# A change to a kernel

A Trainium2 kernel in raw Bass. Each change is traced through the code before it is run; then its result is given, and at the end why.

## The inputs

From the reference program:

~~~python
kernel_name = 'mk_prb_d2_jaxref_r8_9a049a'
~~~

The reference program's inputs, by name, type and shape:

~~~text
L0_attn_u: float32 [2, 2048, 128]
L0_attn_w_in: float32 [384, 128]
L0_attn_b_in: float32 [384]
L0_attn_conv_w: float32 [384, 3]
L0_attn_conv_b: float32 [384]
L0_attn_w1: float32 [64, 33]
L0_attn_b1: float32 [64]
L0_attn_w2: float32 [256, 64]
L0_attn_b2: float32 [256]
L0_attn_filt_bias: float32 [2, 128]
L0_attn_filt_decay: float32 [2, 128]
L0_attn_w_out: float32 [128, 128]
L0_attn_b_out: float32 [128]
L0_ffn_router_w: float32 [128, 8]
L0_ffn_router_bias: float32 []
L0_ffn_gate_w: float32 [8, 128, 64]
L0_ffn_up_w: float32 [8, 128, 64]
L0_ffn_down_w: float32 [8, 64, 128]
L0_ffn_s_gate_w: float32 [128, 256]
L0_ffn_s_up_w: float32 [128, 256]
L0_ffn_s_down_w: float32 [256, 128]
L1_attn_wq: float32 [128, 128]
L1_attn_bq: float32 [128]
L1_attn_wk: float32 [128, 128]
L1_attn_bk: float32 [128]
L1_attn_wv: float32 [128, 128]
L1_attn_bv: float32 [128]
L1_attn_wo: float32 [128, 128]
L1_attn_bo: float32 [128]
L1_ffn_W_A: float32 [8, 64, 128]
L1_ffn_W_B: float32 [8, 256, 64]
L1_ffn_W_up: float32 [8, 256, 128]
L1_ffn_W_down: float32 [8, 128, 256]
~~~

## The kernel

This version passes the check below. Parts that the changes do not touch are left out, as marked.

~~~python
import math
import numpy as np
import concourse.bass as bass
from concourse import mybir
from contextlib import ExitStack
F32 = mybir.dt.float32
ALU = mybir.AluOpType
ACT = mybir.ActivationFunctionType
AX = mybir.AxisListType
P = 128
B, L, D = 2, 2048, 128
NI = L // P
T = B * NI
TOK = B * L
CH = 512
NCH = TOK // CH
TPC = CH // P
OD = 3 * D
K1 = 2 * NI
NK = K1 // 2 + 1
EMB, FH = 33, 64
E0, I0, IS = 8, 64, 256
M0 = E0 * I0 // P
N0 = M0 + IS // P
E1, R1, F1W = 8, 64, 256
# ... lines 26 to 32 stand in the diff
PI2_LO = 2 * math.pi - PI2_HI
PI_IN = 3.1415925
def hyena_moe_program(nc, x, w_inT, conv_w, conv_b, b_in, peT, w1T, b1, w2b, fdec, fbias, w_outT, b_out,
                      rout_w, rout_b, gate0, up0, down0, wq, wkv, bkv, bq, wo, bo, w_a, w_b, w_up, w_dn,
                      dft_f, dft_i, dft_b, idft_b, negt, ident, before, heads, expert_of, edges,
                      out):
    wexp = [nc.dram_tensor(f"expert_weights_{n}", (T, 8, P), F32, kind="Internal").ap() for n in range(2)]
    ctx = ExitStack()
    with ctx:
        words = [0]
        arena = ctx.enter_context(nc.sbuf_tensor("arena", [P, 53000], F32))
        def region(n):
            at = words[0]
            words[0] += n
            assert words[0] <= 53000, words[0]
            return at
        def view(at, *dims, parts=P):
            n = int(np.prod(dims))
            v = arena[0:parts, at:at + n]
            if len(dims) == 1:
                return v
            names = "abcd"[:len(dims)]
            return v.rearrange("p (%s) -> p %s" % (" ".join(names), " ".join(names)),
                               **{c: d for c, d in zip(names, dims)})
        IDENT = view(region(P), P)
# ... lines 58 to 61 left out
        HEADS = view(region(P), P)
        EXPOF = view(region(E1 * PAIRS), PAIRS, E1)
        EDGES = view(region(2), 2)
        ROUTB = view(region(1), 1)
        B1 = view(region(1), 1, parts=FH)
        BQ = view(region(1), 1)
        BO = view(region(1), 1)
        BOUT = view(region(D), D)
        ROUTW = view(region(E0), E0)
# ... lines 71 to 77 stand in the diff
        rV = region(T * D)
        rH = region(NK * 2 * 2 * D)
        rA = region(K1 * 2 * D + 8)
        rY = region(4096)
        rF = region(NK * 3 * P)
        rI = region(NK * 3 * P)
        X = view(rX, T, D)
        G = view(rG, T, 2, D)
        V = view(rV, T, D)
        VG = view(rV, B * 16, NI, 8)
# ... lines 88 to 93 left out
        FT = view(rY, 2, CH)
# ... lines 95 to 98 left out
        WRES = view(rH + 4096, 3, OD)
        RBIAS = view(rH + 4096 + 3 * OD, 3, OD)
        CWB = view(rH + 4096 + 6 * OD, 3, OD)
        BINB = view(rH + 4096 + 9 * OD, OD)
        CBB = view(rH + 4096 + 10 * OD, OD)
        WIN = view(rH + 3712, OD)
# ... lines 105 to 124 left out
        WOUT = view(small + 6 * D + FH, D)
# ... lines 126 to 131 left out
        VT = view(rY + 3072, 2, CH)
        assert rY + 4096 == rF
        XNR = view(rY + 2048, 2, TPC, D)
        KVS = view(rH, 3, 2, 2 * P + 1)
        KEX = view(rH + 1544, 3, 2, P)
        KVB = view(rH + 2400, B, P)
        KSB = view(rH + 2656, B, P)
        KSC = view(rH + 2912, B, 1)
        XNT1 = view(rG, TOK)
# ... lines 141 to 145 left out
        LOG1, SCO1, COR1, RNK1 = (view(q0 + 32 * n, TPC, 8) for n in range(4))
# ... lines 147 to 157 left out
        WKV = view(rW + 6784, 2 * P)
        WO = view(rW + 7040, P)
        BKV = view(rW + 7168, 2 * P)
# ... lines 161 to 166 left out
        PS = [ctx.enter_context(nc.psum_tensor(f"bank{n}", [P, CH], F32)) for n in range(8)]
        def bank(n, *dims, at=0):
            n_words = int(np.prod(dims))
            v = PS[n][:, at:at + n_words]
            names = "abcd"[:len(dims)]
            return v if len(dims) == 1 else v.rearrange(
                "p (%s) -> p %s" % (" ".join(names), " ".join(names)), **{c: d for c, d in zip(names, dims)})
# ... lines 174 to 179 stand in the diff
        ld_w0 = sem("ld_w0")
        ld_filt = sem("ld_filt")
# ... lines 182 to 184 left out
        ld_w1 = sem("ld_w1")
# ... lines 186 to 189 left out
        half_set = sem("half_set")
# ... lines 191 to 198 left out
        rt_exp = sem("rt_exp")
        rt_w = sem("rt_w")
# ... lines 201 to 207 stand in the diff
        res_out = sem("res_out")
        bout_in = sem("bout_in")
# ... lines 210 to 228 left out
        ft_in = sem("ft_in")
# ... lines 230 to 239 left out
        gated = sem("gated")
        vt_mm = sem("vt_mm")
        vt_in = sem("vt_in")
        o_mm = sem("o_mm")
        o_added = sem("o_added")
        ln1_var = sem("ln1_var")
        ln1_rstd = sem("ln1_rstd")
        ln1_xn = sem("ln1_xn")
        xnt1_mm = sem("xnt1_mm")
        xnt1_in = sem("xnt1_in")
        log1_in = sem("log1_in")
        sqrt1 = sem("sqrt1")
# ... lines 252 to 258 left out
        one_set = sem("one_set")
        kv_mm = sem("kv_mm")
        kv_bias = sem("kv_bias")
        k_min = sem("k_min")
        k_exp = sem("k_exp")
        k_fm = sem("k_fm")
        kvs_mm = sem("kvs_mm")
        kv_mask = sem("kv_mask")
# ... lines 267 to 281 left out
        weighted1 = sem("weighted1")
        down1_mm = sem("down1_mm")
# ... lines 284 to 293 stand in the diff
            return A[:, :, s:s + n, :].rearrange("p g s c -> p s g c")
        def h_blocks(j):
# ... lines 296 to 298 left out
        def add_down(dve, ck):
            dve.wait_ge(down_mm, N0 * (ck + 1))
            xs = X[:, TPC * ck:TPC * (ck + 1), :]
            nc.vector.tensor_tensor(out=xs, in0=bank(4 + ck % 2, TPC, D), in1=xs, op=ALU.add).then_inc(x_added, 1)
        outv = out.rearrange("b (i a) c -> a (b i) c", a=P)
        def store(sp, ck):
            sp.wait_ge(y_sum, ck + 1)
            sp.dma_start(outv[:, TPC * ck:TPC * (ck + 1), :], ST1[:, ck % 2]).then_inc(st_out[ck % 2], 16)
# ... lines 307 to 324 stand in the diff
                sp.dma_start(dst, src).then_inc(ld_const, 16)
            for dst, src in ((W1S, w1T), (W2S, w2b), (FDB, fdec.partition_broadcast(P)),
                             (FBB, fbias.partition_broadcast(P)), (WOUT, w_outT)):
                sp.dma_start(dst, src).then_inc(ld_filt, 16)
            sp.dma_start(PET, peT).then_inc(ld_pe, 16)
            sp.wait_ge(lnt_done, NCH)
            for dst, src in ((GW0, gate0), (UW0, up0), (DW0, down0)):
                sp.dma_start(dst, src).then_inc(ld_w0, 16)
            sp.dma_start(MF, dft_f).then_inc(ld_dft, 16)
            sp.wait_ge(rt_out, 2)
            sp.dma_start(wexp[0].rearrange("(n t) e a -> (t e) n a", n=2), WTT).then_inc(st_wexp, 16)
            sp.wait_ge(st_wexp, 16)
            sp.dma_start(MI, dft_i).then_inc(ld_idft, 16)
            for ck in range(NCH):
                for m in range(M0):
                    if ck:
                        sp.wait_ge(weighted, M0 * (ck - 1) + m + 1)
                    for e2 in range(2):
                        src = wexp[0][TPC * ck:TPC * (ck + 1), 2 * m + e2, :]
                        sp.dma_start(WB0[64 * e2:64 * e2 + 64, m, :].rearrange("p (t a) -> p t a", a=P),
                                     src.partition_broadcast(64)).then_inc(ld_wexp0[m], 16)
            sp.wait_ge(i1_mm, 2 * NK)
            sp.wait_ge(wb_zero, 1)
            for e in range(E1):
                h0 = 64 * (e % 2)
                sp.dma_start(WB1[h0:h0 + 64, 2 * e:2 * e + 2, :], w_b[e]).then_inc(ld_w1, 16)
            for dst, src in ((WA1, w_a), (UP1, w_up), (DN1, w_dn), (WQ, wq), (WKV, wkv), (WO, wo),
                             (BKV, bkv.partition_broadcast(P))):
                sp.dma_start(dst, src).then_inc(ld_w1, 16)
            for ck in range(NCH):
                sp.wait_ge(wt1_in, ck + 1)
                sp.dma_start(wexp[1][TPC * ck:TPC * (ck + 1)].rearrange("t e a -> (t e) a"), WTT1)\
                  .then_inc(st_wexp1, 16)
                sp.wait_ge(st_wexp1, 16 * (ck + 1))
                for e in range(E1):
                    if ck:
                        sp.wait_ge(weighted1, M1 * (ck - 1) + 2 * e + 2)
# ... lines 362 to 368 left out
            sp.wait_ge(st_out[0], 16 * NCH // 2)
            sp.wait_ge(st_out[1], 16 * NCH // 2)
        @block.gpsimd
        def _(pool):
            done = [0]
            def link(ins):
                done[0] += 1
                ins.then_inc(pool_chain, 1)
                pool.wait_ge(pool_chain, done[0])
            for dst, src in ((WIN, w_inT), (CWB, conv_w.rearrange("k o -> (k o)").partition_broadcast(P)
# ... lines 379 to 393 stand in the diff
            link(nc.gpsimd.tensor_tensor(out=RBIAS[:, 0, :], in0=RBIAS[:, 0, :], in1=CWB[:, 2, :], op=ALU.add))
            link(nc.gpsimd.tensor_tensor(out=RBIAS[:, 0, :], in0=RBIAS[:, 0, :], in1=CBB, op=ALU.add))
            for n, d in ((1, 0), (2, 2)):
                link(nc.gpsimd.tensor_scalar(out=CWB[:, d, :], in0=CWB[:, d, :], scalar1=EDGES[:, n - 1:n],
# ... lines 398 to 404 stand in the diff
                                              in1=BOUT.unsqueeze(1).broadcast_to((P, TPC, D)), op=ALU.add)
            ins.then_inc(bout_in, 1)
            for ck in range(NCH):
                for m in range(M0):
# ... lines 409 to 411 left out
                    nc.gpsimd.tensor_tensor(out=AM0[:, n % 3, :], in0=AM0[:, n % 3, :], in1=WB0[:, m, :],
                                            op=ALU.mult).then_inc(weighted, 1)
            for j in range(NI // 2):
                pool.wait_ge(h_dec, j + 1)
                hv = h_blocks(j)
                nc.gpsimd.tensor_tensor(out=hv, in0=hv, in1=FBB.rearrange("p (g c) -> p g c", c=8).unsqueeze(1)
                                        .broadcast_to((P, 2, 2 * D // 8, 8)),
                                        op=ALU.add).then_inc(h_ready, 1)
            for c in range(2):
                for k in range(NK):
# ... lines 422 to 428 left out
                    nc.gpsimd.tensor_tensor(out=YS[:, s, 1, :], in0=T1[:, s, 1, :], in1=T2[:, s, 0, :],
                                            op=ALU.add).then_inc(y_in, 1)
# ... lines 431 to 454 stand in the diff
                act.wait_ge(lnt_done, j + 1)
                nc.scalar.activation(XNT[:, 1 + CH * j:1 + CH * (j + 1)], PS[j % 4][:, :], ACT.Copy)\
# ... lines 457 to 474 left out
            def block_copies(t):
                def ft(j):
                    J = 8 * t + j
                    act.wait_ge(f0_mm, J + 1)
                    if J >= 2:
# ... lines 480 to 486 stand in the diff
                    nc.scalar.activation(a_slot(2 * j + 1), a_bank(K), ACT.Copy).then_inc(a_in[1], 1)
                ft(0)
# ... lines 489 to 493 left out
            for k in range(1, NK, 2):
                act.wait_ge(f2_mm, k + 1)
                nc.scalar.activation(H[:, k], bank(k % 3, 2, 2 * D), ACT.Copy).then_inc(spec_act, 1)
            for c in range(2):
                block_copies(c + 1)
                for k in range(NK):
# ... lines 500 to 502 left out
                    nc.scalar.activation(a_rows(s, n), bank(3 + q % 3, n, 2 * D // 4, 4), ACT.Copy).then_inc(z_in, 1)
                for p in range(16):
                    q = 16 * c + p
                    act.wait_ge(i2_mm, q + 1)
# ... lines 507 to 530 stand in the diff
                if ck:
                    act.wait_ge(y_mm, ck)
                nc.scalar.activation(OT1, PS[4 + ck % 2][:, :], ACT.Identity, bias=BO).then_inc(ot_in, 1)
            for ck in range(NCH):
                for m in range(M1):
# ... lines 536 to 540 left out
                    if ck and m == 2:
                        finish(ck - 1)
# ... lines 543 to 553 stand in the diff
                            act.wait_ge(nd_mm, ck)
                        nc.scalar.activation(QPS, PS[6][:, :], ACT.Relu, bias=BQ).then_inc(q_relu, 1)
# ... lines 556 to 558 left out
        def _(dve):
            done = [0]
            def link(ins):
                done[0] += 1
                ins.then_inc(dve_chain, 1)
                dve.wait_ge(dve_chain, done[0])
            def stats(t0, n):
                for t in range(t0, t0 + n):
                    ins = nc.vector.bn_stats(out=STAT[:, t, :], in_=X[:, t, :])
                link(ins)
                for t in range(t0, t0 + n):
                    ins = nc.vector.bn_aggr(out=MV[:, t, :], in_=STAT[:, t, :])
                link(ins)
                return nc.vector.tensor_scalar(out=RSTD[:, t0:t0 + n], in0=MV[:, t0:t0 + n, 1], scalar1=EPS,
                                               scalar2=None, op0=ALU.add)
            def normed(t, dst):
                return nc.vector.tensor_scalar(out=dst, in0=X[:, t, :], scalar1=MV[:, t, 0:1],
                                               scalar2=RSTD[:, t:t + 1], op0=ALU.subtract, op1=ALU.mult)
# ... lines 577 to 592 left out
            def normalise(dst, src, red, inv, tiny, n):
                link(nc.vector.tensor_reduce(out=red, in_=src, axis=AX.X, op=ALU.add))
                if tiny:
                    link(nc.vector.tensor_scalar(out=red, in0=red, scalar1=tiny, scalar2=None, op0=ALU.add))
                link(nc.vector.reciprocal(inv, red))
# ... lines 598 to 604 stand in the diff
                    stats(8 * q, 8).then_inc(ln_var, 1)
                if q:
                    dve.wait_ge(ln_rstd, q)
                    for t in range(8 * (q - 1), 8 * q):
                        ins = normed(t, XN[:, t, :])
                    ins.then_inc(ln_xn, 1)
                if q >= 2:
                    j = 2 * (q - 2)
                    dve.wait_ge(lnt_done, j + 1)
# ... lines 614 to 620 stand in the diff
            nc.vector.tensor_copy(SHIFT[:, 1, 0:P - 1], XNT[:, L - P + 2:L + 1]).then_inc(edge_set, 1)
            dve.wait_ge(rt_logit, 1)
# ... lines 623 to 628 stand in the diff
                    link(normalise(WGT3, SCO, RED, RED2, None, T))
                    link(nc.vector.tensor_copy(SCO, WGT3))
                    link(nc.vector.tensor_scalar(out=COR, in0=SCO, scalar1=ROUTB, scalar2=None, op0=ALU.add))
                vj, ve = pairs_of(COR, T)
# ... lines 633 to 645 left out
                if t == 18:
                    normalise(WGT3, COR, RED, RED2, 1e-20, T).then_inc(rt_w, 1)
# ... lines 648 to 655 left out
                nc.vector.tensor_tensor(out=VG[:, 16 * (t // NI):16 * (t // NI) + 16, t % NI, :],
                                        in0=bank(t % 4, 16, 8, at=2 * D),
                                        in1=RBIAS[:, kind, 2 * D:OD].rearrange("p (g c) -> p g c", c=8),
                                        op=ALU.add).then_inc(res_out, 1)
            dve.wait_ge(bout_in, 1)
            for ck in range(NCH):
                for m in range(N0):
# ... lines 663 to 667 left out
                    nc.vector.tensor_tensor(out=AM0[:, n % 3, :], in0=PS[2 + n % 2][:, :], in1=SG0[:, n % 2, :],
                                            op=ALU.mult).then_inc(mult_done, 1)
# ... lines 670 to 699 left out
            dve.wait_ge(dec_exp, 1 + NI)
            for j in range(NI // 2):
                dve.wait_ge(h_mm, j + 1)
                nc.vector.tensor_tensor(out=h_blocks(j), in0=bank(4 + j % 4, 2, 2 * D // 8, 8),
                                        in1=DEC[:, 2 * j:2 * j + 2, :].rearrange("p i (g c) -> p i g c", c=8),
                                        op=ALU.mult).then_inc(h_dec, 1)
            def block_copies(t):
                for j in range(8):
                    K = 16 * t + 2 * j
                    dve.wait_ge(f1_mm, K + 1)
                    nc.vector.tensor_copy(a_slot(2 * j), a_bank(K)).then_inc(a_in[0], 1)
            block_copies(0)
            for k in range(0, NK, 2):
                dve.wait_ge(f2_mm, k + 1)
                nc.vector.tensor_copy(H[:, k], bank(k % 3, 2, 2 * D)).then_inc(spec_dve, 1)
            for c in range(2):
# ... lines 716 to 719 left out
                for k in range(NK):
# ... lines 721 to 724 left out
                    xs = bank(q % 3, 2, B, D)
                    for part, dst in ((0, T1), (1, T2)):
                        h = H[:, k, part, D * c:D * (c + 1)].unsqueeze(1).unsqueeze(1).broadcast_to((P, 2, B, D))
                        ins = nc.vector.tensor_tensor(out=dst[:, q % 2].rearrange("p r (b c) -> p r b c", b=B),
                                                      in0=xs, in1=h, op=ALU.mult)
                    ins.then_inc(prod_in, 1)
                for r in range(8):
# ... lines 732 to 735 left out
                    if c:
                        dst = V[:, NI * b:NI * (b + 1), c0:c0 + 32].rearrange("p i (g s) -> p g i s", s=4)
                        nc.vector.tensor_tensor(out=dst, in0=bank(R % 4, 8, NI, 4), in1=gate, op=ALU.mult)\
                          .then_inc(gated, 1)
                        continue
                    for h in range(2):
                        dst = VG[:, 16 * b + 4 * (r % 4):16 * b + 4 * (r % 4) + 4, :, 4 * h:4 * h + 4]
# ... lines 743 to 785 stand in the diff
                    dve.wait_ge(sc_mm, ck)
                g = GH[:, ck % 2, m, :]
                nc.vector.tensor_tensor(out=SQ1[:, m, :], in0=g, in1=g, op=ALU.mult).then_inc(sq_in, 1)
            def router_rank(ck):
                dve.wait_ge(sc_mm, ck + 1)
                nc.vector.tensor_copy(LOG1, bank(7, TPC, 8)).then_inc(log1_in, 1)
                dve.wait_ge(log1_in, ck + 1)
                rank_ties(LOG1, CMP1[0], TPC)
                rank_larger(LOG1, *CMP1, TPC)
            def router_sub(ck):
                chosen(CMP1[0], RNK1, 2)
                dve.wait_ge(sqrt1, ck + 1)
                link(nc.vector.tensor_reduce(out=RED11, in_=SCO1, axis=AX.X, op=ALU.max))
                nc.vector.tensor_tensor(out=SCO1, in0=SCO1, in1=per_tile(RED11, TPC), op=ALU.subtract)\
                  .then_inc(sub1, 1)
            def router_weights(ck):
                dve.wait_ge(exp1, ck + 1)
                link(nc.vector.tensor_tensor(out=COR1, in0=RNK1, in1=SCO1, op=ALU.mult))
                normalise(WGT13, COR1, RED11, RED12, None, TPC).then_inc(w1_in, 1)
            def weights_out(ck):
                dve.wait_ge(wt1_mm, ck + 1)
# ... lines 807 to 818 stand in the diff
                    dve.wait_ge(st_out[ck % 2], 16 * (ck // 2))
                nc.vector.tensor_tensor(out=ST1[:, ck % 2], in0=bank(6, TPC, D),
                                        in1=X[:, TPC * ck:TPC * (ck + 1), :], op=ALU.add).then_inc(y_sum, 1)
            for ck in range(NCH):
                for m in range(M1):
# ... lines 824 to 828 left out
                    nc.vector.tensor_tensor(out=AM1[:, n % 3, :], in0=PS[2 + n % 2][:, :], in1=SG1[:, n % 2, :],
                                            op=ALU.mult).then_inc(mult1, 1)
                    if ck and m == Y_AT:
                        finish(ck - 1)
                    if ck + 1 < NCH:
# ... lines 834 to 839 left out
                        if m == SC_AT + 3:
                            router_weights(ck + 1)
                        if m == WT_AT:
                            weights_out(ck + 1)
                    if m == Q_AT:
# ... lines 845 to 851 stand in the diff
                        dve.wait_ge(nd_mm, ck + 1)
                        link(nc.vector.tensor_scalar(out=DEN, in0=PS[7][:, :], scalar1=1e-6, scalar2=None,
                                                     op0=ALU.add))
                        for h in range(2):
                            hs = slice(CH // 2 * h, CH // 2 * (h + 1))
                            ins = nc.vector.reciprocal(DEN[:, hs], DEN[:, hs])
                        link(ins)
                        if ck:
                            dve.wait_ge(wo_mm, ck)
                        nc.vector.tensor_tensor(out=ATT, in0=PS[6][:, :], in1=DEN, op=ALU.mult).then_inc(att_in, 1)
            finish(NCH - 1)
# ... lines 863 to 869 stand in the diff
                if j >= 4:
                    pe.wait_ge(lnt_act if j % 2 else lnt_dve, (j - 4) // 2 + 1)
                for t in range(TPC):
                    ins = nc.tensor.transpose(PS[j % 4][:, P * t:P * (t + 1)], XN[:, TPC * j + t, :], IDENT)
# ... lines 874 to 883 stand in the diff
                    pe.wait_ge(rt_w, 1)
                    for n in range(2):
                        nc.tensor.transpose(PS[6 + n][:, 0:P], WGT[:, P * n:P * (n + 1)], IDENT).then_inc(rt_tr, 1)
# ... lines 887 to 897 left out
            pe.wait_ge(res_out, T)
# ... lines 899 to 910 left out
            for n in range(NCH * N0 + 2):
                if n < NCH * N0:
# ... lines 913 to 916 left out
                    mm(PS[n % 2][:, :], GW0[:, m, :], xc, start=True, stop=True).then_inc(g_mm, 1)
                    if n >= 2:
                        pe.wait_ge(mult_done, n - 1)
                    mm(PS[2 + n % 2][:, :], UW0[:, m, :], xc, start=True, stop=True).then_inc(u_mm, 1)
# ... lines 921 to 937 left out
            for j in range(NI // 2):
                if j >= 4:
                    pe.wait_ge(h_dec, j - 3)
                for i in range(2):
                    t = 2 * j + i
                    ins = mm(PS[4 + j % 4][:, 2 * D * i:2 * D * (i + 1)], SINT[:, P * t:P * (t + 1)], W2S,
                             start=True, stop=True)
                ins.then_inc(h_mm, 1)
# ... lines 946 to 967 stand in the diff
                for j in range(8):
                    if j < 7:
# ... lines 970 to 990 left out
            pe.wait_ge(h_ready, NI // 2)
            pe.wait_ge(h_dec, NI // 2)
# ... lines 993 to 1001 left out
            for c in range(2):
# ... lines 1003 to 1016 left out
                for p in range(18):
# ... lines 1018 to 1024 left out
                    if p >= 2:
# ... lines 1026 to 1028 left out
                        if q % 2 == 0 and R >= 4:
                            pe.wait_ge(gated, R - 3)
                        for n in range(4):
# ... lines 1032 to 1083 stand in the diff
                elif ck == 1:
                    pe.wait_ge(wt1_in, 1)
                elif ck:
                    pe.wait_ge(y_sum if m else att_in, ck - 1)
                mm(PS[7 - m % 2][:, :], WA1[:, m, :], XNT1[:, CH * ck:CH * (ck + 1)], start=True, stop=True)\
                  .then_inc(gh_mm, 1)
            def norms(ck):
                pe.wait_ge(gh_in, PAIRS * ck + 3)
                pe.wait_ge(sq_in, PAIRS * (ck + 1))
                for t in range(TPC):
                    for m in range(PAIRS):
                        ins = mm(bank(7, TPC, 8)[:, t, :], SQ1[:, m, P * t:P * (t + 1)], EXPOF[:, m, :],
                                 start=(m == 0), stop=(m == PAIRS - 1))
                ins.then_inc(sc_mm, 1)
# ... lines 1098 to 1107 stand in the diff
                    pe.wait_ge(ot_in, ck - 1)
                pe.wait_ge(weighted1, n + 1)
                mm(PS[4 + ck % 2][:, :], DN1[:, m, :], AM1[:, n % 3, :], start=(m == 0), stop=False)\
                  .then_inc(down1_mm, 1)
                if m == M1 - 1:
                    pe.wait_ge(att_in, ck + 1)
                    mm(PS[4 + ck % 2][:, :], WO, ATT, start=False, stop=True).then_inc(wo_mm, 1)
            def back(ck):
                pe.wait_ge(ot_in, ck + 1)
# ... lines 1117 to 1123 stand in the diff
                    xc = XNT1[:, CH * ck:CH * (ck + 1)]
                    if n >= 2:
                        pe.wait_ge(silu1, n - 1)
                    mm(PS[n % 2][:, :], WB1[:, m, :], GH[:, ck % 2, m // 4, :], start=True, stop=True)\
# ... lines 1128 to 1130 left out
                    mm(PS[2 + n % 2][:, :], UP1[:, m, :], xc, start=True, stop=True).then_inc(u1_mm, 1)
# ... lines 1132 to 1142 left out
                if ck < NCH:
                    if m == Q_AT:
                        pe.wait_ge(gh_in, PAIRS * min(ck + 2, NCH))
                        mm(PS[6][:, :], WQ, xc, start=True, stop=True).then_inc(q_mm, 1)
                    if m == ND_AT:
# ... lines 1148 to 1151 left out
                        mm(PS[7][:, :], KSB[:, b, :], QPS, start=True, stop=True).then_inc(nd_mm, 1)
# ... lines 1153 to 1181 left out
    before = np.broadcast_to((np.arange(8)[None, :] < np.arange(8)[:, None]), (P, 8, 8))
# ... lines 1183 to 1226 left out
~~~

## The check

Each version is built for the chip and then run in the instruction-level simulator with its race detector on. The run must end, and the outputs must be finite and agree with the reference within bounds. A version can fail by a data race, a semaphore race, a deadlock, NaN or inf, wrong values, a read of memory that it has not written, or a refusal by the build. The simulator fills memory that was never written with NaN and refuses most reads of bytes that still belong to an earlier tile. The race detector takes semaphore waits and drains, with what follows from them, as order. Queue order serves between TensorE's matmuls and transposes, except in the row-tile case below; on another engine it does not order a compute instruction's write after an earlier compute instruction's read, whatever the distance. It also counts as data races, when nothing orders them, two engines on one PSUM bank and 32-partition quadrant, reads included; two matmuls from different row tiles of one tiling mode into one bank and quadrant; and two Pool instructions in which different Q7 cores both read or both write the same 16 partitions, the cores being counted from each operand's start partition. A wait on an engine's compute instruction covers its earlier compute instructions. Most reads of SBUF or PSUM bytes last written under another tensor's name are refused, padding included.

## Change 1, to the kernel above

~~~diff
--- before.py
+++ after.py
@@ -26,7 +26,8 @@
 M1 = E1 * F1W // P
 PAIRS = E1 // 2
 EPS = 1e-5
-Y_AT, GH_AT, SC_AT, Q_AT, WT_AT, ND_AT = 3, 4, 8, 9, 12, 13
+Y_AT, GH_AT, SC_AT, Q_AT, WT_AT, ND_AT = 3, 4, 8, 10, 12, 13
+PREP_AT = 9
 Z_AT, SIN_AT = 4, 30
 MAGIC = 12582912.0
 PI2_HI = 6.28125
@@ -71,7 +72,8 @@
         MV = view(region(2 * T), T, 2)
         RSTD = view(region(T), T)
         STAT = view(region(6 * T), T, 6)
-        HALF = view(region(T), T)
+        HALF = view(region(8), 8)
+        ROOT = view(region(TPC * 8), TPC, 8)
         SHIFT = view(region(2 * P), 2, P)
         rX = region(T * D)
         rG = region(T * 2 * D)
@@ -174,6 +176,7 @@
         def sem(name):
             return ctx.enter_context(nc.semaphore(name))
         ld_const = sem("ld_const")
+        ld_ident = sem("ld_ident")
         wo_mm = sem("wo_mm")
         ld_x = [sem(f"ld_x{n}") for n in range(4)]
         ld_res = sem("ld_res")
@@ -201,7 +204,6 @@
         rt_tr = sem("rt_tr")
         rt_out = sem("rt_out")
         dve_chain = sem("dve_chain")
-        res_w = sem("res_w")
         pool_chain = sem("pool_chain")
         edge_set = sem("edge_set")
         res_mm = sem("res_mm")
@@ -284,10 +286,11 @@
         ot_in = sem("ot_in")
         y_mm = sem("y_mm")
         y_sum = sem("y_sum")
-        N_CONST = 14 * 16
+        N_CONST = 13 * 16
         block = ctx.enter_context(nc.Block())
+        F1_BANKS = (4, 5, 0, 1)
         def a_bank(K):
-            return PS[2 + K % 4][:, :]
+            return PS[F1_BANKS[K % 4]][:, :]
         def a_slot(n):
             return arena[:, rA + CH * n:rA + CH * (n + 1)]
         def a_rows(s, n):
@@ -307,18 +310,19 @@
         def gate_copy(act, ck, m):
             act.wait_ge(gh_mm, PAIRS * ck + m + 1)
             nc.scalar.activation(GH[:, ck % 2, m, :], PS[7 - m % 2][:, :], ACT.Copy).then_inc(gh_in, 1)
-        def router_sqrt(act, ck):
-            act.wait_ge(log1_in, ck + 1)
-            nc.scalar.activation(SCO1, LOG1, ACT.Sqrt).then_inc(sqrt1, 1)
+        def router_root(pool, ck):
+            pool.wait_ge(log1_in, ck + 1)
+            nc.gpsimd.tensor_tensor(out=SCO1, in0=LOG1, in1=ROOT, op=ALU.pow).then_inc(sqrt1, 1)
         def router_exp(act, ck):
             act.wait_ge(sub1, ck + 1)
             nc.scalar.activation(SCO1, SCO1, ACT.Exp).then_inc(exp1, 1)
         @block.sync
         def _(sp):
             xv = x.rearrange("b (i a) c -> a (b i) c", a=P)
+            sp.dma_start(IDENT, ident).then_inc(ld_ident, 16)
             for n in range(4):
                 sp.dma_start(X[:, 8 * n:8 * n + 8, :], xv[:, 8 * n:8 * n + 8, :]).then_inc(ld_x[n], 16)
-            for dst, src in ((IDENT, ident), (ROUTW, rout_w), (ROUTB, rout_b.partition_broadcast(P)),
+            for dst, src in ((ROUTW, rout_w), (ROUTB, rout_b.partition_broadcast(P)),
                              (BEFORE, before), (EDGES, edges), (BOUT, b_out.partition_broadcast(P)), (DFTB, dft_b),
                              (IDFTB, idft_b), (NEGT, negt), (HEADS, heads), (EXPOF, expert_of), (B1, b1), (BQ, bq),
                              (BO, bo)):
@@ -379,15 +383,17 @@
                                             .rearrange("p (k o) -> p k o", k=3)),
                              (BINB, b_in.partition_broadcast(P)), (CBB, conv_b.partition_broadcast(P))):
                 pool.dma_start(dst, src).then_inc(ld_res, 16)
+            nc.gpsimd.memset(SHIFT[:, :, :], 0.0).then_inc(half_set, 1)
             nc.gpsimd.memset(HALF, -0.5).then_inc(half_set, 1)
+            nc.gpsimd.memset(ROOT, 0.5).then_inc(half_set, 1)
+            pool.wait_ge(ld_res, 64)
+            for d in range(3):
+                link(nc.gpsimd.tensor_tensor(out=WRES[:, d, :], in0=WIN, in1=CWB[:, d, :], op=ALU.mult))
             for n in range(4):
                 pool.wait_ge(ln_var, n + 1)
                 rs = RSTD[:, 8 * n:8 * n + 8]
                 nc.gpsimd.tensor_tensor(out=rs, in0=rs, in1=HALF[:, 0:8], op=ALU.pow).then_inc(ln_rstd, 1)
-            pool.wait_ge(ld_res, 64)
             pool.wait_ge(ld_const, N_CONST)
-            for d in range(3):
-                link(nc.gpsimd.tensor_tensor(out=WRES[:, d, :], in0=WIN, in1=CWB[:, d, :], op=ALU.mult))
             for d in range(3):
                 link(nc.gpsimd.tensor_tensor(out=CWB[:, d, :], in0=BINB, in1=CWB[:, d, :], op=ALU.mult))
             link(nc.gpsimd.tensor_tensor(out=RBIAS[:, 0, :], in0=CWB[:, 0, :], in1=CWB[:, 1, :], op=ALU.add))
@@ -398,7 +404,6 @@
                                              scalar2=None, op0=ALU.mult))
                 link(nc.gpsimd.tensor_tensor(out=RBIAS[:, n, :], in0=RBIAS[:, 0, :], in1=CWB[:, d, :],
                                              op=ALU.subtract))
-            nc.gpsimd.memset(SHIFT[:, :, :], 0.0).then_inc(res_w, 1)
             pool.wait_ge(ln_xn, 4)
             for n in range(NCH):
                 ins = nc.gpsimd.tensor_tensor(out=X[:, TPC * n:TPC * (n + 1), :], in0=X[:, TPC * n:TPC * (n + 1), :],
@@ -431,24 +436,36 @@
             pool.wait_ge(i1_mm, 2 * NK)
             nc.gpsimd.memset(WB1[:, :, :], 0.0).then_inc(wb_zero, 1)
             nc.gpsimd.memset(KVS[:, :, :, 2 * P:2 * P + 1], 1.0).then_inc(one_set, 1)
-            for s_ in range(NCH + 4):
-                if s_ < NCH:
-                    pool.wait_ge(ln1_var, s_ + 1)
-                    rs = RSTD[:, TPC * s_:TPC * (s_ + 1)]
+            for st in range(PREP_AT + 5):
+                if st < NCH:
+                    pool.wait_ge(ln1_var, st + 1)
+                    rs = RSTD[:, TPC * st:TPC * (st + 1)]
                     nc.gpsimd.tensor_tensor(out=rs, in0=rs, in1=HALF[:, 0:TPC], op=ALU.pow).then_inc(ln1_rstd, 1)
-                if s_ >= 4:
-                    for j in (2 * (s_ - 4), 2 * (s_ - 4) + 1):
+                if 5 <= st < NCH + 5:
+                    for j in (2 * (st - 5), 2 * (st - 5) + 1):
+                        pool.wait_ge(k_exp, j + 1)
+                        k = KVS[:, j % 3, :, 0:P]
+                        nc.gpsimd.tensor_tensor(out=k, in0=k, in1=KEX[:, j % 3], op=ALU.add).then_inc(k_fm, 1)
+                if 4 <= st < NCH + 4:
+                    for j in (2 * (st - 4), 2 * (st - 4) + 1):
                         pool.wait_ge(kv_bias, j + 1)
                         if j >= 3:
                             pool.wait_ge(k_fm, j - 2)
                         nc.gpsimd.tensor_scalar(out=KEX[:, j % 3], in0=KVS[:, j % 3, :, 0:P], scalar1=0.0,
                                                 scalar2=None, op0=ALU.min).then_inc(k_min, 1)
-            for n in range(NCH * M1):
+                if st == PREP_AT + 3:
+                    router_root(pool, 0)
+            def multiply(n):
                 ck, m = divmod(n, M1)
                 pool.wait_ge(mult1, n + 1)
                 pool.wait_ge(ld_wexp1[m // 2], 16 * (ck + 1))
                 nc.gpsimd.tensor_tensor(out=AM1[:, n % 3, :], in0=AM1[:, n % 3, :], in1=WBC1[:, m // 2, :],
                                         op=ALU.mult).then_inc(weighted1, 1)
+            for n in range(NCH * M1):
+                ck, m = divmod(n, M1)
+                multiply(n)
+                if m == SC_AT + 1 and ck + 1 < NCH:
+                    router_root(pool, ck + 1)
         @block.scalar
         def _(act):
             for j in range(1, NCH, 2):
@@ -480,7 +497,7 @@
                         act.wait_ge(f1_mm, 2 * (J - 1))
                     if t and j < 2:
                         act.wait_ge(i3_mm, 16 * (t - 1))
-                    nc.scalar.activation(FT[:, J % 2, :], PS[J % 2][:, :], ACT.Copy).then_inc(ft_in, 1)
+                    nc.scalar.activation(FT[:, J % 2, :], PS[6 + J % 2][:, :], ACT.Copy).then_inc(ft_in, 1)
                 def a(j):
                     K = 16 * t + 2 * j + 1
                     act.wait_ge(f1_mm, K + 1)
@@ -507,24 +524,27 @@
                     if q >= 4:
                         act.wait_ge(i3_mm, q - 3)
                     nc.scalar.activation(ZT[:, q % 4, :], PS[4 + q % 4][:, :], ACT.Copy).then_inc(zt_in, 1)
-            for st in range(NCH + 5):
+            for st in range(PREP_AT + 5):
                 if st < NCH:
                     act.wait_ge(vt_mm, st + 1)
                     if st >= 2:
                         act.wait_ge(o_mm, st - 1)
-                    nc.scalar.activation(VT[:, st % 2, :], PS[0][:, :], ACT.Copy).then_inc(vt_in, 1)
+                    nc.scalar.activation(VT[:, st % 2, :], PS[6][:, :], ACT.Copy).then_inc(vt_in, 1)
                 if 3 <= st < NCH + 3:
                     j = st - 3
                     act.wait_ge(xnt1_mm, j + 1)
-                    nc.scalar.activation(XNT1[:, CH * j:CH * (j + 1)], PS[2][:, :], ACT.Copy).then_inc(xnt1_in, 1)
+                    nc.scalar.activation(XNT1[:, CH * j:CH * (j + 1)], PS[0][:, :], ACT.Copy).then_inc(xnt1_in, 1)
                 if 4 <= st < NCH + 4:
                     for j in (2 * (st - 4), 2 * (st - 4) + 1):
                         act.wait_ge(k_min, j + 1)
+                        k = KVS[:, j % 3, :, 0:P]
+                        nc.scalar.activation(k, k, ACT.Relu)
                         nc.scalar.activation(KEX[:, j % 3], KEX[:, j % 3], ACT.Exp).then_inc(k_exp, 1)
-            for m in range(PAIRS):
-                gate_copy(act, 0, m)
-            router_sqrt(act, 0)
-            router_exp(act, 0)
+                if st == PREP_AT:
+                    for m in range(PAIRS):
+                        gate_copy(act, 0, m)
+                if st == PREP_AT + 4:
+                    router_exp(act, 0)
             def finish(ck):
                 act.wait_ge(down1_mm, M1 * (ck + 1))
                 act.wait_ge(wo_mm, ck + 1)
@@ -543,11 +563,9 @@
                     if ck + 1 < NCH:
                         if GH_AT <= m < GH_AT + PAIRS:
                             gate_copy(act, ck + 1, m - GH_AT)
-                        if m == SC_AT + 1:
-                            router_sqrt(act, ck + 1)
                         if m == SC_AT + 3:
                             router_exp(act, ck + 1)
-                    if m == Q_AT:
+                    if m == Q_AT + 1:
                         act.wait_ge(q_mm, ck + 1)
                         act.wait_ge(q_min, ck + 1)
                         if ck:
@@ -598,7 +616,7 @@
                 return nc.vector.tensor_tensor(out=dst, in0=src, in1=per_tile(inv, n), op=ALU.mult)
             nc.vector.memset(XNT[:, 0:1], 0.0)
             nc.vector.memset(XNT[:, TOK + 1:TOK + 2], 0.0)
-            dve.wait_ge(half_set, 1)
+            dve.wait_ge(half_set, 3)
             for q in range(5):
                 if q < 4:
                     dve.wait_ge(ld_x[q], 16)
@@ -614,7 +632,6 @@
                     nc.vector.tensor_copy(XNT[:, 1 + CH * j:1 + CH * (j + 1)], PS[j % 4][:, :]).then_inc(lnt_dve, 1)
             dve.wait_ge(lnt_done, 7)
             nc.vector.tensor_copy(XNT[:, 1 + CH * 6:1 + CH * 7], PS[2][:, :]).then_inc(lnt_dve, 1)
-            dve.wait_ge(res_w, 1)
             dve.wait_ge(lnt_act, 4)
             dve.wait_ge(lnt_dve, 4)
             nc.vector.tensor_copy(SHIFT[:, 0, 1:P], XNT[:, 1 + L:L + P])
@@ -623,6 +640,7 @@
             link(nc.vector.tensor_copy(LOG, bank(4, T, 8)))
             link(nc.vector.tensor_reduce(out=RED, in_=LOG, axis=AX.X, op=ALU.max))
             nc.vector.tensor_tensor(out=SCO, in0=LOG, in1=per_tile(RED, T), op=ALU.subtract).then_inc(rt_sub, 1)
+            dve.wait_ge(pool_chain, 13)
             for t in range(T):
                 if t == 2:
                     dve.wait_ge(rt_exp, 1)
@@ -743,43 +761,6 @@
                         ins = nc.vector.tensor_tensor(out=dst, in0=bank(R % 4, 8, NI, 4)[:, h:8:2],
                                                       in1=gate[:, h:8:2], op=ALU.mult)
                     ins.then_inc(gated, 1)
-            dve.wait_ge(one_set, 1)
-            for st in range(1, NCH + 6):
-                if st <= NCH:
-                    j = st - 1
-                    dve.wait_ge(o_mm, j + 1)
-                    xs = X[:, TPC * j:TPC * (j + 1), :]
-                    nc.vector.tensor_tensor(out=xs, in0=bank(1, TPC, D), in1=xs, op=ALU.add).then_inc(o_added, 1)
-                    dve.wait_ge(o_added, j + 1)
-                    stats(TPC * j, TPC).then_inc(ln1_var, 1)
-                if 5 <= st <= NCH + 4:
-                    for j in (2 * (st - 5), 2 * (st - 5) + 1):
-                        dve.wait_ge(k_exp, j + 1)
-                        k = KVS[:, j % 3, :, 0:P]
-                        nc.vector.scalar_tensor_tensor(out=k, in0=k, scalar=0.0, in1=KEX[:, j % 3], op0=ALU.max,
-                                                       op1=ALU.add).then_inc(k_fm, 1)
-                if st <= NCH:
-                    j = st - 1
-                    dve.wait_ge(ln1_rstd, j + 1)
-                    if j >= 2:
-                        dve.wait_ge(xnt1_mm, j - 1)
-                    for t in range(TPC):
-                        ins = normed(TPC * j + t, XNR[:, j % 2, t, :])
-                    ins.then_inc(ln1_xn, 1)
-                if 4 <= st < NCH + 4:
-                    for j in (2 * (st - 4), 2 * (st - 4) + 1):
-                        dve.wait_ge(kv_mm, j + 1)
-                        if j >= 3:
-                            dve.wait_ge(kvs_mm, 2 * (j - 2))
-                        nc.vector.tensor_tensor(out=KVS[:, j % 3, :, 0:2 * P], in0=bank(3 + j % 2, 2, 2 * P),
-                                                in1=BKV.unsqueeze(1).broadcast_to((P, 2, 2 * P)), op=ALU.add)\
-                          .then_inc(kv_bias, 1)
-            for b in range(B):
-                dve.wait_ge(kvs_mm, NI * (b + 1))
-                nc.vector.tensor_tensor(out=KVB[:, b, :], in0=PS[5 + b][:, 0:P], in1=HEADS, op=ALU.mult)
-                link(nc.vector.tensor_copy(KSC[:, b, :], PS[5 + b][:, P:P + 1]))
-                nc.vector.tensor_scalar(out=KSB[:, b, :], in0=HEADS, scalar1=KSC[:, b, :], scalar2=None,
-                                        op0=ALU.mult).then_inc(kv_mask, 1)
             def square(ck, m):
                 dve.wait_ge(gh_in, PAIRS * ck + m + 1)
                 if ck:
@@ -807,12 +788,48 @@
                 if ck:
                     dve.wait_ge(st_wexp1, 16 * ck)
                 nc.vector.tensor_copy(WTT1, PS[7][0:TPC * 8, 0:P]).then_inc(wt1_in, 1)
-            for m in range(PAIRS):
-                square(0, m)
-            router_rank(0)
-            router_sub(0)
-            router_weights(0)
-            weights_out(0)
+            dve.wait_ge(one_set, 1)
+            for st in range(1, PREP_AT + 7):
+                if st <= NCH:
+                    j = st - 1
+                    dve.wait_ge(o_mm, j + 1)
+                    xs = X[:, TPC * j:TPC * (j + 1), :]
+                    nc.vector.tensor_tensor(out=xs, in0=bank(7, TPC, D), in1=xs, op=ALU.add).then_inc(o_added, 1)
+                    dve.wait_ge(o_added, j + 1)
+                    stats(TPC * j, TPC).then_inc(ln1_var, 1)
+                if 4 <= st < NCH + 4:
+                    for j in (2 * (st - 4), 2 * (st - 4) + 1):
+                        dve.wait_ge(kv_mm, j + 1)
+                        if j >= 3:
+                            dve.wait_ge(kvs_mm, 2 * (j - 2))
+                        nc.vector.tensor_tensor(out=KVS[:, j % 3, :, 0:2 * P], in0=bank(1 + j % 2, 2, 2 * P),
+                                                in1=BKV.unsqueeze(1).broadcast_to((P, 2, 2 * P)), op=ALU.add)\
+                          .then_inc(kv_bias, 1)
+                if st <= NCH:
+                    j = st - 1
+                    dve.wait_ge(ln1_rstd, j + 1)
+                    if j >= 2:
+                        dve.wait_ge(xnt1_mm, j - 1)
+                    for t in range(TPC):
+                        ins = normed(TPC * j + t, XNR[:, j % 2, t, :])
+                    ins.then_inc(ln1_xn, 1)
+                if st == PREP_AT + 1:
+                    for m in range(PAIRS):
+                        square(0, m)
+                if st == PREP_AT + 2:
+                    router_rank(0)
+                if st == PREP_AT + 3:
+                    router_sub(0)
+                if st == PREP_AT + 4:
+                    router_weights(0)
+                if st == PREP_AT + 6:
+                    weights_out(0)
+            dve.wait_ge(kvs_mm, T)
+            for b in range(B):
+                nc.vector.tensor_tensor(out=KVB[:, b, :], in0=PS[5][:, 256 * b:256 * b + P], in1=HEADS, op=ALU.mult)
+                link(nc.vector.tensor_copy(KSC[:, b, :], PS[5][:, 256 * b + P:256 * b + P + 1]))
+                nc.vector.tensor_scalar(out=KSB[:, b, :], in0=HEADS, scalar1=KSC[:, b, :], scalar2=None,
+                                        op0=ALU.mult).then_inc(kv_mask, 1)
             def finish(ck):
                 dve.wait_ge(y_mm, ck + 1)
                 if ck >= 2:
@@ -845,7 +862,7 @@
                         dve.wait_ge(q_mm, ck + 1)
                         nc.vector.tensor_scalar(out=QMN, in0=PS[6][:, :], scalar1=BQ, scalar2=0.0,
                                                 op0=ALU.add, op1=ALU.min).then_inc(q_min, 1)
-                    if m == Q_AT + 1:
+                    if m == Q_AT + 2:
                         dve.wait_ge(q_exp, ck + 1)
                         nc.vector.tensor_tensor(out=QPS, in0=QPS, in1=QEX, op=ALU.add).then_inc(q_fm, 1)
                     if m == ND_AT:
@@ -863,7 +880,7 @@
         @block.tensor
         def _(pe):
             mm = nc.tensor.matmul
-            pe.wait_ge(ld_const, N_CONST)
+            pe.wait_ge(ld_ident, 16)
             for j in range(NCH):
                 if j % 2 == 0:
                     pe.wait_ge(ln_xn, j // 2 + 1)
@@ -874,10 +891,11 @@
                 ins.then_inc(lnt_done, 1)
             pe.wait_ge(lnt_act, 4)
             pe.wait_ge(lnt_dve, 4)
+            pe.wait_ge(ld_const, N_CONST)
             for t in range(T):
                 ins = mm(bank(4, T, 8)[:, t, :], XNT[:, 1 + P * t:1 + P * (t + 1)], ROUTW, start=True, stop=True)
             ins.then_inc(rt_logit, 1)
-            pe.wait_ge(res_w, 1)
+            pe.wait_ge(pool_chain, 3)
             pe.wait_ge(edge_set, 1)
             for t in range(T):
                 if t == 22:
@@ -946,22 +964,26 @@
             def block_dft(t, src):
                 def transposes(j):
                     J = 8 * t + j
+                    if t >= 2 and j % 4 == 0:
+                        pe.wait_ge(gated, 8 * (t - 2) + j + 4)
                     if J >= 2:
                         pe.wait_ge(ft_in, J - 1)
                     for n in range(4):
                         g = 4 * j + n
-                        ins = nc.tensor.transpose(PS[J % 2][:, P * n:P * (n + 1)], src[:, g], IDENT)
+                        ins = nc.tensor.transpose(PS[6 + J % 2][:, P * n:P * (n + 1)], src[:, g], IDENT)
                     ins.then_inc(f0_mm, 1)
                 def rows(j):
                     J = 8 * t + j
                     pe.wait_ge(ft_in, J + 1)
                     for h in range(2):
                         K = 2 * J + h
+                        if t >= 2 and j == 1:
+                            pe.wait_ge(gated, 8 * (t - 1))
                         if K >= 4:
                             pe.wait_ge(a_in[K % 2], (K - 4) // 2 + 1)
                         for n in range(2):
                             m = 2 * h + n
-                            ins = mm(PS[2 + K % 4][:, 256 * n:256 * (n + 1)], FT[:, J % 2, P * m:P * (m + 1)],
+                            ins = mm(a_bank(K)[:, 256 * n:256 * (n + 1)], FT[:, J % 2, P * m:P * (m + 1)],
                                      DFTB, start=True, stop=True)
                         ins.then_inc(f1_mm, 1)
                 transposes(0)
@@ -1032,52 +1054,6 @@
                             ins = mm(PS[R % 4][:, 256 * (q % 2) + 64 * n:256 * (q % 2) + 64 * (n + 1)],
                                      ZT[:, q % 4, P * n:P * (n + 1)], IDFTB, start=True, stop=True)
                         ins.then_inc(i3_mm, 1)
-                pe.wait_ge(gated, 8 * (c + 1))
-            for st in range(NCH + 6):
-                if st < NCH:
-                    if st:
-                        pe.wait_ge(vt_in, st)
-                    for t in range(TPC):
-                        ins = nc.tensor.transpose(PS[0][:, P * t:P * (t + 1)], V[:, TPC * st + t, :], IDENT)
-                    ins.then_inc(vt_mm, 1)
-                if 1 <= st <= NCH:
-                    j = st - 1
-                    pe.wait_ge(vt_in, j + 1)
-                    if j:
-                        pe.wait_ge(o_added, j)
-                    for t in range(TPC):
-                        ins = mm(PS[1][:, D * t:D * (t + 1)], VT[:, j % 2, P * t:P * (t + 1)], WOUT,
-                                 start=True, stop=True)
-                    ins.then_inc(o_mm, 1)
-                if 4 <= st < NCH + 4:
-                    if st == 4:
-                        pe.wait_ge(ld_w1, 15 * 16)
-                    pe.wait_ge(xnt1_in, st - 3)
-                    for j in (2 * (st - 4), 2 * (st - 4) + 1):
-                        if j >= 2:
-                            pe.wait_ge(kv_bias, j - 1)
-                        for i in range(2):
-                            t = 2 * j + i
-                            ins = mm(PS[3 + j % 2][:, 256 * i:256 * (i + 1)], XNT1[:, P * t:P * (t + 1)], WKV,
-                                     start=True, stop=True)
-                        ins.then_inc(kv_mm, 1)
-                if 3 <= st < NCH + 3:
-                    j = st - 3
-                    pe.wait_ge(ln1_xn, j + 1)
-                    if j:
-                        pe.wait_ge(xnt1_in, j)
-                    for t in range(TPC):
-                        ins = nc.tensor.transpose(PS[2][:, P * t:P * (t + 1)], XNR[:, j % 2, t, :], IDENT)
-                    ins.then_inc(xnt1_mm, 1)
-                if 5 <= st < NCH + 5:
-                    for i in (2 * (st - 5), 2 * (st - 5) + 1):
-                        pe.wait_ge(k_fm, i + 1)
-                        for h in range(2):
-                            t = 2 * i + h
-                            mm(PS[5 + t // NI][:, 0:P + 1], KVS[:, i % 3, h, 0:P], KVS[:, i % 3, h, P:2 * P + 1],
-                               start=(t % NI == 0), stop=(t % NI == NI - 1)).then_inc(kvs_mm, 1)
-            pe.wait_ge(kv_mask, B)
-            pe.wait_ge(kv_bias, T // 2)
             def gates(ck, m):
                 if m >= 2:
                     pe.wait_ge(gh_in, PAIRS * ck + m - 1)
@@ -1098,10 +1074,62 @@
             def weights_back(ck):
                 pe.wait_ge(w1_in, ck + 1)
                 nc.tensor.transpose(PS[7][0:TPC * 8, 0:P], WGT1, IDENT).then_inc(wt1_mm, 1)
-            for m in range(PAIRS):
-                gates(0, m)
-            norms(0)
-            weights_back(0)
+            for st in range(PREP_AT + 6):
+                if st < NCH:
+                    if st % (NCH // B) == 0:
+                        pe.wait_ge(gated, 8 + st + 4)
+                    if st:
+                        pe.wait_ge(vt_in, st)
+                    for t in range(TPC):
+                        ins = nc.tensor.transpose(PS[6][:, P * t:P * (t + 1)], V[:, TPC * st + t, :], IDENT)
+                    ins.then_inc(vt_mm, 1)
+                if 1 <= st <= NCH:
+                    j = st - 1
+                    pe.wait_ge(vt_in, j + 1)
+                    if j:
+                        pe.wait_ge(o_added, j)
+                    for t in range(TPC):
+                        ins = mm(PS[7][:, D * t:D * (t + 1)], VT[:, j % 2, P * t:P * (t + 1)], WOUT,
+                                 start=True, stop=True)
+                    ins.then_inc(o_mm, 1)
+                if 4 <= st < NCH + 4:
+                    if st == 4:
+                        pe.wait_ge(ld_w1, 15 * 16)
+                    pe.wait_ge(xnt1_in, st - 3)
+                    for j in (2 * (st - 4), 2 * (st - 4) + 1):
+                        if j >= 2:
+                            pe.wait_ge(kv_bias, j - 1)
+                        for i in range(2):
+                            t = 2 * j + i
+                            ins = mm(PS[1 + j % 2][:, 256 * i:256 * (i + 1)], XNT1[:, P * t:P * (t + 1)], WKV,
+                                     start=True, stop=True)
+                        ins.then_inc(kv_mm, 1)
+                if 3 <= st < NCH + 3:
+                    j = st - 3
+                    pe.wait_ge(ln1_xn, j + 1)
+                    if j:
+                        pe.wait_ge(xnt1_in, j)
+                    else:
+                        pe.wait_ge(gated, 16)
+                    for t in range(TPC):
+                        ins = nc.tensor.transpose(PS[0][:, P * t:P * (t + 1)], XNR[:, j % 2, t, :], IDENT)
+                    ins.then_inc(xnt1_mm, 1)
+                if 5 <= st < NCH + 5:
+                    for i in (2 * (st - 5), 2 * (st - 5) + 1):
+                        pe.wait_ge(k_fm, i + 1)
+                        for h in range(2):
+                            t = 2 * i + h
+                            mm(PS[5][:, 256 * (t // NI):256 * (t // NI) + P + 1], KVS[:, i % 3, h, 0:P], KVS[:, i % 3, h, P:2 * P + 1],
+                               start=(t % NI == 0), stop=(t % NI == NI - 1)).then_inc(kvs_mm, 1)
+                if st == PREP_AT:
+                    pe.wait_ge(o_added, NCH)
+                    pe.wait_ge(vt_in, NCH)
+                    for m in range(PAIRS):
+                        gates(0, m)
+                if st == PREP_AT + 1:
+                    norms(0)
+                if st == PREP_AT + 5:
+                    weights_back(0)
             def down1_step(n):
                 ck, m = divmod(n, M1)
                 if m == 0 and ck >= 2:
@@ -1117,7 +1145,7 @@
                 for t in range(TPC):
                     ins = nc.tensor.transpose(PS[6][:, P * t:P * (t + 1)], OT1[:, P * t:P * (t + 1)], IDENT)
                 ins.then_inc(y_mm, 1)
-            pe.wait_ge(kvs_mm, T)
+            pe.wait_ge(kv_mask, B)
             for n in range(NCH * M1 + 2):
                 ck, m = divmod(n, M1)
                 if n < NCH * M1:
~~~

### Trace

**1. Hunks in order.**
- Constants: Q_AT 9 to 10; new PREP_AT = 9.
- Regions: HALF shrinks to 8 words; new ROOT of 32 words.
- Semaphores: ld_ident is new, res_w is removed, N_CONST = 13·16.
- F1_BANKS is (4,5,0,1), used by `a_bank`.
- The root moves from ACT to Pool `pow`.
- IDENT gets its own DMA, issued first.
- Pool: the memsets of SHIFT, HALF and ROOT raise half_set three times. The WRES products move ahead of the rstd work.
- Pool preparation loop: rstd, a new k_fm add, k_min and `router_root(pool, 0)`. The later roots sit inside the multiply loop.
- ACT: FT reads banks 6/7, VT bank 6, XNT1 bank 0. A new Relu works on KVS. gate_copy and router_exp move into the stage loop.
- DVE: waits half_set 3 and pool_chain 13. The stage loop loses k_fm and gains router steps. The mask reads bank 5 only.
- PE: waits ld_ident, then ld_const later, pool_chain 3, and finer `gated` waits. New banks are 6, 7, 1/2, 0 and 5. Gates, norms and weights_back move into the loop.

**2. Constants and early loads.** The const list now holds ROUTW, ROUTB, BEFORE, EDGES, BOUT, DFTB, IDFTB, NEGT, HEADS, EXPOF, B1, BQ and BO, which is 13 DMAs, and N_CONST = 208 agrees. The first transposes read IDENT after `pe.wait_ge(ld_ident, 16)`. ROUTW is read after the ld_const wait. Words: HALF goes from 32 to 8 and ROOT adds 32, a net growth of 8 words; the total cannot be formed from the printed lines.

**3. Removed res_w.** It covered three things.
- WRES for PE: the three `link` calls come first on Pool, so pool_chain 3 is exactly those products.
- RBIAS for DVE: 3 WRES, 3 CWB, 3 RBIAS[0] and 2·2 edge links give 13, so `dve.wait_ge(pool_chain, 13)` matches.
- The SHIFT memset: it is covered by `dve.wait_ge(half_set, 3)` before the copies into SHIFT. PE still waits edge_set.

**4. Does Pool read WIN and CWB too early?** `pool.wait_ge(ld_res, 64)` covers four DMAs of 16 each and now stands ahead of the products. HALF is written before the first `pow`, and that `pow` waits ln_var, which DVE raises only after half_set 3. Closed.

**5. DFT banks.** For t = 0 the call lies in omitted lines. For t = 2, K = 32 and 33 go to banks 4 and 5. K = 34 and 35 go to banks 0 and 1 after `pe.wait_ge(gated, 8 * (t - 1))`, that is 8, so the R%4 readers are done. The transposes at j = 0 wait gated 4 and use bank 6, those at j = 1 use bank 7, both of which ACT read as PS[4+q%4]; the ZT wait ahead of the i3 matmuls is in omitted lines. No fault shows in the printed ones.

**6. Bank 5 shared by both KV sums.** Tiles t = 0..15 use columns 0..128 and t = 16..31 use columns 256..384. The start at t = 16 clears the whole bank's written bits, as the Trainium skill says in "PSUM — Partial Sum Buffer", but not its data. The first group had its last matmul at t = 15, so nothing is added to it afterwards. DVE reads after kvs_mm 32. Sound.

**7. Relu on KVS.** ACT waits k_min j+1, so Pool's read of KVS is done. It rewrites k in place, then Exp raises k_exp. Pool's add waits k_exp j+1, and that wait covers the Relu as well. The three-operand `scalar_tensor_tensor` is thus replaced by two plain operations, both in SBUF. The data order is right.

**8. Can the new stage order of Pool advance?** NCH = 4096/512 = 8. The old DVE loop ran k_fm for j = 0,1 at its own st = 5, before kv_bias of j = 2,3 in that stage. k_fm is now in Pool's loop, behind that stage's ln1_var wait. The first trips:
- Pool st = 0..3 wait ln1_var 1..4, raised at DVE st = 1..4. DVE st = 1 then waits ln1_rstd 1, which Pool st = 0 gives.
- PE st = 3 transposes XNR of j = 0 into bank 0, and ACT st = 3 raises xnt1_in 1. PE st = 4 makes kv_mm 1 and 2. DVE st = 4 raises kv_bias 1 and 2.
- Pool st = 4 waits ln1_var 5. DVE st = 5 raises it at its start, after o_mm 5 from PE st = 5. Pool then runs k_min for j = 0,1, and ACT st = 4 gives k_exp 1 and 2. These all proceed.

**9. Stage 5.** DVE st = 5, after its stats, enters the kv_bias part with j = 2 and 3.
- j = 2: kv_mm 3 is available from PE st = 5, and there is no reuse wait.
- j = 3: `if j >= 3: dve.wait_ge(kvs_mm, 2 * (j - 2))` waits kvs_mm ≥ 2.
- kvs_mm first rises at PE st = 5, i = 0, after `pe.wait_ge(k_fm, i + 1)`, that is k_fm ≥ 1.
- k_fm is now raised only by Pool. j = 0 belongs to st = 5, since `2 * (st - 5)` = 0.
- Pool at st = 5 first runs `if st < NCH: pool.wait_ge(ln1_var, st + 1)`. As 5 < 8, it waits ln1_var ≥ 6.
- ln1_var reaches 6 only through `stats(TPC * j, TPC).then_inc(ln1_var, 1)` with j = 5, at DVE st = 6, which follows the blocked wait in DVE's stream.

**10. Could some count satisfy one of these waits early?** `stats` returns one `tensor_scalar`, so ln1_var gains 1 per DVE stage: five after st = 5. k_fm has no other producer now that the DVE block is removed. kvs_mm gains only from the matmuls behind k_fm. DVE waits for PE, PE for Pool, and Pool for DVE. The cycle holds on every schedule.

**11. Remaining places, briefly.** Moved gates: PE at st = 9 waits o_added 8 and vt_in 8 before banks 7 and 6 are reused. norms(0) at st = 10 waits gh_in and sq_in, and ACT's gate copies at st = 9 do not need later PE stages. The Q_AT shifts are consistent: matmul at 10, ACT at 11, DVE add at 12, ND at 13. None of this is reached.

**12. Weighing.** The printed lines show no race or bad read ahead of stage 5. The cycle in steps 9 and 10 is certain: DVE on kvs_mm 2, PE on k_fm 1, Pool on ln1_var 6. The forecast is that the run stops there without completing.

Verdict before the run: it deadlocks (chance of passing: 3 in 100).

### Result

The version deadlocked.

~~~text
DeadlockException: Deadlock detected!
simulate(): machine quiescent with 38 timeline(s) still parked — deadlock:
  core 0 I-1655: parked on SemWait { wait: SyncWait { sync_type: semaphore, id: 201, ant_name: Some("k_min"), wait_mode: sem_ge_imm, wait_value: Some(3), wait_reg: None }, receive_overhead_ns: 8 }
  core 0 I-195: parked on SemWait { wait: SyncWait { sync_type: semaphore, id: 195, ant_name: Some("wt1_in"), wait_mode: sem_ge_imm, wait_value: Some(1), wait_reg: None }, receive_overhead_ns: 0 }
  core 0 I-3111: parked on SemWait { wait: SyncWait { sync_type: semaphore, id: 204, ant_name: Some("kvs_mm"), wait_mode: sem_ge_imm, wait_value: Some(2), wait_reg: None }, receive_overhead_ns: 7 }
  core 0 I-5932: parked on SemWait { wait: SyncWait { sync_type: semaphore, id: 203, ant_name: Some("k_fm"), wait_mode: sem_ge_imm, wait_value: Some(1), wait_reg: None }, receive_overhead_ns: 29 }
[cut]
~~~

## Trying a fix

Steps 9 and 10 name this fault. The message's parked waits match: `kvs_mm` 2 is DVE's, `k_fm` 1 PE's, `k_min` 3 ACT's, held behind Pool. The message is cut before Pool's `ln1_var` 6. The repair must let stage 5's adds run before that wait.

~~~diff
--- before.py
+++ after.py
@@ -438,8 +438,4 @@
             nc.gpsimd.memset(KVS[:, :, :, 2 * P:2 * P + 1], 1.0).then_inc(one_set, 1)
             for st in range(PREP_AT + 5):
-                if st < NCH:
-                    pool.wait_ge(ln1_var, st + 1)
-                    rs = RSTD[:, TPC * st:TPC * (st + 1)]
-                    nc.gpsimd.tensor_tensor(out=rs, in0=rs, in1=HALF[:, 0:TPC], op=ALU.pow).then_inc(ln1_rstd, 1)
                 if 5 <= st < NCH + 5:
                     for j in (2 * (st - 5), 2 * (st - 5) + 1):
@@ -447,4 +443,8 @@
                         k = KVS[:, j % 3, :, 0:P]
                         nc.gpsimd.tensor_tensor(out=k, in0=k, in1=KEX[:, j % 3], op=ALU.add).then_inc(k_fm, 1)
+                if st < NCH:
+                    pool.wait_ge(ln1_var, st + 1)
+                    rs = RSTD[:, TPC * st:TPC * (st + 1)]
+                    nc.gpsimd.tensor_tensor(out=rs, in0=rs, in1=HALF[:, 0:TPC], op=ALU.pow).then_inc(ln1_rstd, 1)
                 if 4 <= st < NCH + 4:
                     for j in (2 * (st - 4), 2 * (st - 4) + 1):
~~~

At Pool stage 5 the adds need only `k_exp` 1 and 2, which ACT stage 4 gives. PE then raises `kvs_mm` 2, DVE finishes stage 5, and its stage 6 raises `ln1_var` 6. Stages 6 and 7 repeat this; later ones have no `ln1_var` wait. No count or region changes. The remaining risk is a bank race hidden in unprinted lines, likely around the first DFT block, where the transposes now use banks 6 and 7. Chance of passing: 77 in 100.

The patched version passed the check.

The passing run confirms that the ring was the whole of what the check objected to, and the patch cures it by reordering Pool's queue; the patched version was not run on a chip. At stages 5 to 7 the `ln1_rstd` step now stands behind the adds and their `k_exp` waits. The feared race at banks 6 and 7 was a guess at left-out lines; the check found none.

## Why change 1 failed

The rule comes from the code: a queue is passed in order, so a wait placed ahead of an increment must not need a later stage of an engine that is itself held until that increment comes. No other printed line raises these semaphores. Before the change, Vector itself ran the `k_fm` step for j = 0, 1 at its stage 5, ahead of that stage's kv_bias work. A chip would hang too, since the Trainium skill's "Debugging Trainium Hangs" names unsatisfiable semaphore waits as a cause (not run).

The trace in hindsight. The forecast was right. Steps 9 and 10 decided it, and they hold. Step 5 rested partly on left-out lines, the first `block_dft` calls and the ZT wait, and said so. The failing run reports only the deadlock. In the passing run of the patched version the checker raised no objection to the bank moves, the shared bank 5 or the removed `res_w`; none of these was tested alone.

To carry over. When a step moves to another engine's stage loop, list the waits that now precede it in that queue. For each wait that the moved step's increment releases, directly or through other engines, check from its first trip on that none of them needs a later stage of the engine that this wait blocks.
